# A change to a kernel

A Trainium2 kernel in raw Bass. Each change is traced through the code before it is run; then its result is given, and at the end why.

## The inputs

From the reference program:

~~~python
kernel_name = 'mk_adaln_ffn_d1_seqx_r2_6d4edf'
~~~

The reference program's inputs, by name, type and shape:

~~~text
x: float32 [2, 2048, 512]
cond_64: float32 [2, 64]
mask_BxS_bf1: bool [2, 2048]
L0_cond_g_norm: float32 [512]
L0_cond_Wq: float32 [512, 1024]
L0_cond_Wkv: float32 [512, 128]
L0_cond_q_scale: float32 [64]
L0_cond_k_scale: float32 [64]
L0_cond_null_attn_bias: float32 [16]
L0_cond_w0: float32 [1, 512]
L0_cond_b0: float32 [512]
L0_cond_g0: float32 [512]
L0_cond_w1: float32 [512, 512]
L0_cond_b1: float32 [512]
L0_cond_g1: float32 [512]
L0_cond_w2: float32 [512, 16]
L0_cond_b2: float32 [16]
L0_cond_Wout: float32 [1024, 512]
L0_cond_g_out: float32 [512]
L0_ffn_packed_weight: int32 [65536]
L0_ffn_weight_scale: float32 [1]
L0_ffn_bias: float32 [512]
~~~

## The kernel

This version passes the check below. Parts that the changes do not touch are left out, as marked.

~~~python
from contextlib import ExitStack
import concourse.bass as bass
from concourse import mybir
from concourse.alu_op_type import AluOpType as ALU
F32 = mybir.dt.float32
F16 = mybir.dt.float16
BF16 = mybir.dt.bfloat16
I32 = mybir.dt.int32
U8 = mybir.dt.uint8
ACT = mybir.ActivationFunctionType
AX = mybir.AxisListType
P = 128
B = 2
S = 2048
D = 512
H = 16
DH = 64
KC = D // P
# ... lines 19 to 25 stand in the diff
WSCALE = 64.0
UNIT = 64.0
SCORE = 8.0 / UNIT ** 2
# ... lines 29 to 31 left out
TABW = LEAD + S
TW = S + P
ROUND = 1.5 * 2.0 ** 23
PAIRS = [(i, q) for i in range(NB) for q in range(2 * i + 2)]
# ... lines 36 to 38 left out
WORK = 16448
# ... lines 40 to 44 left out
def skewed(eng, n, stages):
    top = max(lag for _, lag in stages)
    top += top % 2
    def step(s, known):
        for stage, lag in stages:
            if not known or 0 <= s - lag < n:
                yield stage, lag
    for s in range(top):
        for stage, lag in step(s, True):
            stage(s - lag, (s - lag) % 2)
    with eng.Fori(0, (n - top) // 2) as i:
        for u in range(2):
            for stage, lag in step(0, False):
                stage(i * 2 + (top + u - lag), (u - lag) % 2)
    for s in range(n, n + top):
        for stage, lag in step(s, True):
            stage(s - lag, (s - lag) % 2)
def build(nc, x, cond, mask, g_norm, Wq, Wkv, q_scale, k_scale, null_bias, w0, b0, g0, w1, b1, g1,
          w2, b2, Wout, g_out, packed, w_scale, f_bias, out):
    table = nc.dram_tensor("bias_table", (H, TABW), F32, kind="Internal").ap()
    with ExitStack() as ctx:
        def sb(name, shape, dt):
            return ctx.enter_context(nc.sbuf_tensor(name, shape, dt))
        def sem(name):
            return ctx.enter_context(nc.semaphore(name))
        ps = ctx.enter_context(nc.psum_tensor("ps", [P, 8, 512], F32))
        ident = sb("ident", [P, P], F32)
        ident16 = sb("ident16", [P, P], F16)
        identb = sb("identb", [P, P], BF16)
        flip = sb("flip", [P, P], F32)
        flip16 = sb("flip16", [P, P], F16)
# ... lines 76 to 82 stand in the diff
        ternT = sb("ternT", [P, KC, D], BF16)
        gout_b = sb("gout_b", [P, D], F32)
        fbias_b = sb("fbias_b", [P, D], F32)
        dequant = sb("dequant", [P, 1], F32)
# ... lines 87 to 93 stand in the diff
        qo = sb("qo", [P, H, S // 2], F32)
        qT = qo[:, :, :].bitcast(F16)
        o_all = qo[:, :, :].rearrange("p h (t d) -> p h t d", d=DH)
        kT = sb("kT", [P, 2, S], F16)
        vals = sb("vals", [P, NT, VS], F16)
        p_null = sb("p_null", [P, NT, H], F32)
        tab = sb("tab", [P, 2 * TW], F32)
        work = sb("work", [P, WORK], F32)
        cursor = [0]
        def carve(region, *shape):
            n = 1
            for s in shape:
                n *= s
            a = region[:, cursor[0]:cursor[0] + n]
            cursor[0] += n
            if len(shape) == 2:
                return a.rearrange("p (a b) -> p a b", a=shape[0])
            if len(shape) == 3:
                return a.rearrange("p (a b c) -> p a b c", a=shape[0], b=shape[1])
            return a
        x_in, x_re = (work[:, WORK - k * D:WORK - (k - 2) * D].rearrange("p (u d) -> p u d", u=2) for k in (2, 4))
        xn = carve(work, 2, D)
        xT = carve(work, 2, KC * P).bitcast(F16).rearrange("p u (a c r) -> p u a c r", a=2, r=P)
        q_sb = carve(work, 2, PROJ + 1)
        v_mask = carve(work, 2, VW)
# ... lines 119 to 125 left out
        cursor[0] = 0
# ... lines 127 to 140 left out
        rinv = sb("rinv", [P, 2, H + 1], F32)
        sn_part = sb("sn_part", [P, H], F32)
        sn = sb("sn", [P, 2, H], F32)
        denom = sb("denom", [P, 2, 4], F32)
        rec = sb("rec", [P, 2, 4], F32)
        cursor[0] = 0
# ... lines 147 to 156 left out
        cursor[0] = 11328
# ... lines 158 to 165 left out
        cursor[0] = 0
        w1_sb = carve(flat, KC, D)
        w2_sb = carve(flat, KC, H)
        w0_b, b0_b, g0_b, b1_b, g1_b = (carve(flat, D) for _ in range(5))
        hid = carve(flat, 2, 2, D)
        hid_n = carve(flat, 2, D)
        hid_g = carve(flat, 2, 2, D)
        hid_s = carve(flat, 2, 2, D)
        hidT = carve(flat, 2, 2, D).rearrange("p l u (c r) -> p l u c r", c=KC)
        bias_t = carve(flat, TABW)[0:H, :]
        assert cursor[0] <= H * S // 2
        cursor[0] = 11328 - 7 * D
        packed_sb = carve(work, D).bitcast(I32)
# ... lines 179 to 189 stand in the diff
        m_ve = sb("m_ve", [P, 2, 2, 1], F32)
        m_rstd = sb("m_rstd", [P, 2, 2, 1], F32)
        b2_c = sb("b2_c", [H, 1], F32)
# ... lines 193 to 201 left out
        nk_w = sb("nk_w", [P, DH], F32)
        nk_ss = sb("nk_ss", [P, 1], F32)
# ... lines 204 to 217 stand in the diff
             for l in range(2)]
        bias_row, bias_chain, bias_done, shift_mm, null_shift_ok, table_stored = (sem(n) for n in (
            "bias_row", "bias_chain", "bias_done", "shift_mm", "null_shift_ok", "table_stored"))
        x_ld, c_xr, c_out = ([sem(f"{n}{u}") for u in range(2)] for n in ("x_ld", "c_xr", "c_out"))
        b_st, b_mv, b_ve, b_rstd, b_xn, b_xT, b_xTh, b_xTl, b_proj, b_qc, b_sq, b_ss, b_ssm, b_rinv = (
# ... lines 223 to 230 stand in the diff
        low_dve, low_pool, b_vh, b_snp = (sem(n) for n in ("low_dve", "low_pool", "b_vh", "b_snp"))
        c_high, c_low, c_T, c_Tc, c_z, c_st, c_mv, c_ve, c_rstd, c_zn, c_y, c_am, c_amx, c_rec, c_as, c_rs = (
            sem(n) for n in ("c_high", "c_low", "c_T", "c_Tc", "c_z", "c_st", "c_mv", "c_ve", "c_rstd", "c_zn",
                             "c_y", "c_am", "c_amx", "c_rec", "c_as", "c_rs"))
        c_y1, c_y2, c_yq, c_yT, c_yTc, c_f, c_xb, c_fin = (sem(n) for n in (
            "c_y1", "c_y2", "c_yq", "c_yT", "c_yTc", "c_f", "c_xb", "c_fin"))
        CB = 2 * NP
# ... lines 238 to 246 stand in the diff
        def _(sp):
            sp.sem_inc(tab_ld, 16)
            def bc(a):
                return a.partition_broadcast(P)
            sp.dma_start(packed_sb, packed.rearrange("(p n) -> p n", n=D)).then_inc(ld_tern, 16)
            for dst, src in ((w0_b, w0[0, :]), (b0_b, b0), (g0_b, g0), (b1_b, b1), (g1_b, g1),
                             (nb_b[:, :], null_bias), (qs_b[:, :], q_scale), (qk_scale[:, :], k_scale),
                             (nk_b[:, :], cond[0, :]), (ws_b[:, :], w_scale)):
                sp.dma_start(dst, bc(src)).then_inc(ld_mlp, 16)
            sp.dma_start(gn[:, :], g_norm.rearrange("(c p) -> p c", p=P),
                         allow_slow_non_contiguous=True).then_inc(ld_gain, 16)
            sp.dma_start(w1_sb, w1.rearrange("(c p) n -> p c n", p=P)).then_inc(ld_mlp, 16)
# ... lines 259 to 267 stand in the diff
            for n in range(2):
                sp.dma_start(wout_in[n].rearrange("p (c n) -> p c n", c=KC),
                             Wout[n * D:(n + 1) * D, :].rearrange("(c p) n -> p c n", p=P)).then_inc(ld_out, 16)
            sp.dma_start(gout_b[:, :], bc(g_out)).then_inc(ld_out, 16)
            sp.dma_start(fbias_b[:, :], bc(f_bias)).then_inc(ld_out, 16)
            with sp.Fori(0, B) as b:
                def load_x(t, u):
                    sp.wait_ge(b_xn, NT * b + t + 1)
                    alone(sp)
                    sp.dma_start(x_in[:, u, :], x[b, bass.ds(t * P, P), :]).then_inc(x_ld[u], 16)
                skewed(sp, NT, [(load_x, 0)])
                sp.wait_ge(table_stored, 16)
                with sp.Fori(0, H // 2) as h2:
                    for u in range(2):
                        h = h2 * 2 + u
                        sp.wait_ge(biased, (b * H + h - 1) * NP + CB)
                        sp.wait_ge(tab_ld, 16 * (b * H + h) + 16)
                        alone(sp)
                        src = bass.AP(table.tensor, h * TABW + 1, [[1, P], [1, TW]])
                        sp.dma_start(tab[:, u * TW:(u + 1) * TW], src).then_inc(tab_ld, 16)
                sp.wait_ge(expd, (b + 1) * H * NP)
                alone(sp)
                def reload_x(t, u):
                    sp.wait_ge(c_xb, NT * b + t + 1)
                    alone(sp)
                    sp.dma_start(x_re[:, u, :], x[b, bass.ds(t * P, P), :]).then_inc(c_xr[u], 16)
                skewed(sp, NT, [(reload_x, 0)])
        @block.gpsimd
        def _(pool):
# ... lines 297 to 308 left out
            pool.tensor_copy(ident16[:, :], ident[:, :]).then_inc(consts, 1)
# ... lines 310 to 317 left out
            pool.wait_ge(null_done, 1)
            pool.tensor_tensor(nk_r[:, :], nk_sm[:, :], minus_half[:, 0:1], ALU.pow).then_inc(null_rs, 1)
            def m_power(layer):
                def f(t, u):
                    s = M[layer]
                    pool.wait_ge(s["ve"], t + 1)
                    pool.wait_ge(s["n"], t + 1)
                    pool.tensor_tensor(m_rstd[:, layer, u, :], m_ve[:, layer, u, :], minus_half[:, 0:1],
                                       ALU.pow).then_inc(s["rstd"], 1)
                return f
            def m_gain(layer):
                def f(t, u):
                    s = M[layer]
                    pool.wait_ge(s["n"], t + 1 + 2)
                    pool.wait_ge(s["s"], t + 1)
# ... lines 333 to 340 stand in the diff
                    pool.tensor_tensor(rstd[:, u, :], ve[:, u, :], minus_half[:, 0:1],
                                       ALU.pow).then_inc(b_rstd, 1)
                def b_length(t, u):
                    pool.wait_ge(b_ssm, NT * b + t + 1)
                    pool.tensor_tensor(rinv[:, u, :], ssm[:, u, :], minus_half[:, :],
                                       ALU.pow).then_inc(b_rinv, 1)
                def b_low(t, u):
                    pool.wait_ge(b_hi, 2 * (NT * b + t + 1))
                    pool.tensor_tensor(qhl[:, u, :, DH:P],
                                       qn[:, u, 0:H * DH].rearrange("p (h d) -> p h d", d=DH),
                                       qhl[:, u, :, 0:DH], ALU.subtract).then_inc(b_lo, 1)
                    pool.tensor_tensor(khl[:, u, 2:4, :],
                                       kn[:, u, :].unsqueeze(1).to_broadcast([P, 2, DH]),
                                       khl[:, u, 0:2, :], ALU.subtract).then_inc(b_lo, 1)
                skewed(pool, NT, [(b_low, 4), (b_length, 3), (b_power, 0)])
                def low_part(h, k):
# ... lines 357 to 361 left out
                    pool.tensor_tensor(low[:, k % LRING, :, c0:512], probs[:, r, :, c0:512], high[:, r, :, c0:512],
                                       ALU.subtract).then_inc(low_pool, 1)
                pool.wait_ge(b_pn, NT * (b + 1) + 2)
# ... lines 365 to 378 left out
                def c_gain(t, u):
                    pool.wait_ge(c_zn, NT * b + t + 1 + 2)
                    pool.wait_ge(c_y1, NT * b + t + 1)
                    pool.tensor_tensor(y[:, u, :], zn, gout_b[:, :], ALU.mult).then_inc(c_y, 1)
                def c_resid(t, u):
                    pool.wait_ge(c_xr[u], 8 * (NT * b + t - u) + 16)
                    pool.wait_ge(c_fin, NT * b + t + 1)
                    pool.tensor_tensor(xb[:, u, :], x_re[:, u, :], fbias_b[:, :], ALU.add).then_inc(c_xb, 1)
                skewed(pool, NT, [(c_power, 3), (o_lows, 0), (c_gain, 3), (c_resid, 6)])
        @block.scalar
        def _(act):
# ... lines 390 to 397 left out
            def m_copy(layer):
                def f(t, u):
                    s = M[layer]
# ... lines 401 to 403 left out
                             ).then_inc(s["Tc"], 1)
                return f
# ... lines 406 to 412 stand in the diff
                    act.activation(wo_parts[:, 0, n, bass.ds(t * WO_PIECE, WO_PIECE)],
                                   wout_in[n][:, bass.ds(t * WO_PIECE, WO_PIECE)], ACT.Copy,
# ... lines 415 to 417 left out
            act.sem_inc(M[0]["s"], 2)
            act.sem_inc(M[1]["s"], 2)
            act.sem_inc(M[0]["Tc"], 1)
            act.sem_inc(M[1]["Tc"], 1)
            act.sem_inc(b_qc, 3)
            act.sem_inc(b_ca, 1)
            act.sem_inc(b_pn, 2)
# ... lines 425 to 427 left out
            act.wait_ge(w_gain, 1)
# ... lines 429 to 431 left out
            with act.Fori(0, B) as b:
                def b_xt(t, u):
# ... lines 434 to 436 left out
                    act.copy(xT[:, u, 0, :, :], ps[:, 0, :].rearrange("p (c r) -> p c r", c=KC)
                             ).then_inc(b_xTh, 1)
                def b_q(t, u):
# ... lines 440 to 446 stand in the diff
                    g = NT * b + t
                    act.wait_ge(b_qc, 3 * g + 3 + 3)
                    act.wait_ge(b_ss, g + 1)
                    act.activation(sq, q_sb[:, u, 0:QKW], ACT.Square).then_inc(b_sq, 1)
                def b_high(t, u):
                    g = NT * b + t
                    act.wait_ge(b_qn, g + 1 + 2)
                    act.wait_ge(b_turned, g + 1)
                    act.copy(qhl[:, u, :, 0:DH],
                             qn[:, u, 0:H * DH].rearrange("p (h d) -> p h d", d=DH)).then_inc(b_hi, 1)
                    act.wait_ge(b_kn, g + 1)
                    act.copy(khl[:, u, 0:2, :], kn[:, u, :].unsqueeze(1).to_broadcast([P, 2, DH])
                             ).then_inc(b_hi, 1)
                def b_turn(t, u):
                    g = NT * b + t
                    act.wait_ge(b_turned, g + 1 + 2)
                    act.wait_ge(table_stored, 16)
                    act.copy(qT[:, 0:8, bass.ds(t * P, P)],
                             ps[:, 4, :].bitcast(F16).rearrange("p (h r) -> p h r", r=P)).then_inc(b_ca, 1)
                def b_null(t, u):
                    g = NT * b + t
# ... lines 468 to 474 stand in the diff
                    act.wait_ge(biased, n + 1 + CB)
                    act.activation(probs[:, k % RING, :, c0:512], probs[:, k % RING, :, c0:512], ACT.Exp
                                   ).then_inc(expd, 1)
                def null_part(h, i):
                    n = (b * H + h) * NB + i
                    act.wait_ge(o_added, n + 1)
                    for s in range(4):
                        last = act.activation(null_tmp[:, i % 2, s * VW:(s + 1) * VW], null_v[:, :], ACT.Copy,
                                              scale=p_null[:, 4 * i + s, bass.ds(h, 1)])
                    last.then_inc(null_ready, 1)
                def store_o(h, i):
# ... lines 486 to 488 left out
                    for s in range(4):
                        last = act.activation(o_all[:, bass.ds(h, 1), 4 * i + s, :].squeeze(1),
                                              o_sum[:, i % 2, s, :], ACT.Copy, scale=rec[:, i % 2, s:s + 1])
                    last.then_inc(o_stored, 1)
# ... lines 493 to 507 left out
                def o_highs(t, u):
                    act.wait_ge(c_T, NT * b + t + 1)
                    act.copy(o_hl[:, u, 0, :].rearrange("p (h d) -> p h d", d=DH),
                             o_all[:, :, bass.ds(t, 1), :].squeeze(2)).then_inc(c_high, 1)
                def c_turn(t, u):
                    g = NT * b + t
                    for a in range(2):
                        act.wait_ge(c_T, g + 1 + 2)
                        act.wait_ge(c_z, g + 1)
                        act.copy(oT[:, u, a, :, :],
                                 ps[:, a, :].bitcast(F16).rearrange("p (c r) -> p c r", r=P)).then_inc(c_Tc, 1)
# ... lines 519 to 524 left out
                def store(t, u):
                    act.wait_ge(c_fin, NT * b + t + 1 + 2)
                    act.dma_start(out[b, bass.ds(t * P, P), :], o_fin[:, u, :]).then_inc(c_out[u], 16)
                skewed(act, NT, [(o_highs, 0), (c_turn, 1), (c_yturn, 5), (store, 8)])
            for u in range(2):
                act.wait_ge(c_out[u], 16 * (B * NT // 2) + 16)
        @block.vector
# ... lines 532 to 538 stand in the diff
                dve.tensor_scalar(tern_i[:, s, :], packed_sb, 2 * s, 3, ALU.logical_shift_right,
                                  ALU.bitwise_and).then_inc(tern_chain, 1)
            dve.wait_ge(tern_chain, KC)
            dve.tensor_scalar(tern, tern_i, 1.0, None, ALU.subtract).then_inc(tern_ready, 1)
            dve.wait_ge(ld_mlp, 16 * 14)
            dve.tensor_tensor(qk_scale[:, :], qk_scale[:, :], qs_b[:, :], ALU.mult).then_inc(setup_chain, 1)
            dve.tensor_tensor(nk_w[:, :], nk_b[:, :], nk_b[:, :], ALU.mult).then_inc(setup_chain, 1)
            dve.wait_ge(setup_chain, 2)
            dve.tensor_reduce(qk_abs[:, :], qk_scale[:, :], AX.X, ALU.max, apply_absolute_value=True
                              ).then_inc(setup_chain, 1)
            dve.tensor_reduce(nk_ss[:, :], nk_w[:, :], AX.X, ALU.add).then_inc(setup_chain, 1)
            dve.wait_ge(setup_chain, 4)
            dve.tensor_scalar(nk_sm[:, :], nk_ss[:, :], 1e-24, UNIT ** -2, ALU.max, ALU.mult
                              ).then_inc(null_done, 1)
            dve.wait_ge(consts, 12)
# ... lines 554 to 567 stand in the diff
                                ps[:, 4 + k, :].bitcast(BF16).rearrange("p (c n) -> p c n", c=2)
                                ).then_inc(tern_copied, 1)
            dve.tensor_scalar(dequant[:, :], ws_b[:, :], 1.0 / 127.0, None, ALU.mult).then_inc(setup_chain, 1)
            dve.wait_ge(ld_gain, 16)
            dve.tensor_scalar(gn_piece[:, :].rearrange("p (c n) -> p c n", c=KC),
                              gn[:, :].unsqueeze(2).to_broadcast([P, KC, NT // KC]), WSCALE, None, ALU.mult
                              ).then_inc(w_gain, 1)
            def w_low(t, u):
                dve.wait_ge(w_gain, 1)
                dve.wait_ge(ld_proj, 16 * 3)
# ... lines 578 to 584 stand in the diff
                dve.wait_ge(wo_high, 2 * t + 2)
                for n in range(2):
                    dve.scalar_tensor_tensor(out=wo_parts[:, 1, n, bass.ds(t * WO_PIECE, WO_PIECE)],
                                             in0=wout_in[n][:, bass.ds(t * WO_PIECE, WO_PIECE)],
# ... lines 589 to 594 stand in the diff
                    if layer == 0:
                        dve.scalar_tensor_tensor(out=hid[:, 0, u, :], in0=w0_b,
                                                 scalar=pos[:, bass.ds(t, 1)], in1=b0_b,
                                                 op0=ALU.mult, op1=ALU.add).then_inc(s["h"], 1)
                        dve.wait_ge(s["h"], t + 1)
                    else:
                        dve.wait_ge(M[0]["mm"], t + 1 + 2)
                        dve.tensor_tensor(hid[:, 1, u, :], ps[:, 2 + u, :], b1_b, ALU.add).then_inc(s["h"], 1)
                        dve.wait_ge(s["h"], t + 1 + 2)
                    dve.bn_stats(m_stats[:, layer, :], hid[:, layer, u, :]).then_inc(s["st"], 1)
                    dve.wait_ge(s["st"], t + 1)
                    alone(dve)
                    dve.bn_aggr(m_mv[:, layer, u, :], m_stats[:, layer, :]).then_inc(s["mv"], 1)
                    dve.wait_ge(s["mv"], t + 1)
                    dve.tensor_scalar(m_ve[:, layer, u, :], m_mv[:, layer, u, 1:2], EPS, None, ALU.add
                                      ).then_inc(s["ve"], 1)
                return f
            def m_norm(layer):
                def f(t, u):
                    s = M[layer]
                    dve.wait_ge(s["rstd"], t + 1)
                    dve.wait_ge(s["g"], t + 1)
                    dve.tensor_scalar(hid_n[:, layer, :], hid[:, layer, u, :], m_mv[:, layer, u, 0:1],
                                      m_rstd[:, layer, u, :], ALU.subtract, ALU.mult).then_inc(s["n"], 1)
                return f
            def m_bias(t, u):
# ... lines 621 to 627 stand in the diff
            dve.tensor_tensor(bmax2[:, :], bmax[:, :], nb_c[:, :], ALU.max).then_inc(bias_chain, 1)
            dve.wait_ge(bias_chain, 2)
            dve.scalar_tensor_tensor(out=bmax[:, :], in0=qk_abs[0:H, :], scalar=8.0, in1=bmax2[:, :],
                                     op0=ALU.mult, op1=ALU.add).then_inc(bias_chain, 1)
            dve.wait_ge(bias_chain, 3)
            dve.tensor_scalar(shift[:, :], bmax[:, :], -1.0, HEADROOM, ALU.mult, ALU.add).then_inc(bias_chain, 1)
            dve.wait_ge(bias_chain, 4)
            dve.tensor_scalar(diag[:, :], ident[0:H, 0:H], shift[:, 0:1], None, ALU.mult).then_inc(bias_chain, 1)
            dve.tensor_scalar(bias_t[:, LEAD:TABW], bias_t[:, LEAD:TABW], shift[:, 0:1], None, ALU.add
                              ).then_inc(bias_done, 1)
            dve.wait_ge(shift_mm, 1)
            dve.tensor_tensor(null_shift[:, :], ps[:, 7, 0:H], nb_b[:, :], ALU.add).then_inc(null_shift_ok, 1)
            dve.wait_ge(ld_mask, 16)
            dve.tensor_scalar(maskf[:, :], mask8[:, :], 1.0 / WSCALE, None, ALU.mult).then_inc(setup_chain, 1)
            with dve.Fori(0, B) as b:
                dve.memset(q_sb[:, :, PROJ:PROJ + 1], WSCALE).then_inc(ones_set, 1)
                dve.wait_ge(ones_set, b + 1)
                def b_stat(t, u):
# ... lines 646 to 652 left out
                    dve.tensor_scalar(ve[:, u, :], mv[:, u, 1:2], EPS, None, ALU.add).then_inc(b_ve, 1)
                def b_norm(t, u):
# ... lines 655 to 657 left out
                    dve.tensor_scalar(xn[:, u, :], x_in[:, u, :], mv[:, u, 0:1], rstd[:, u, :],
                                      ALU.subtract, ALU.mult).then_inc(b_xn, 1)
                def b_xlow(t, u):
                    g = NT * b + t
                    dve.wait_ge(b_xTh, g + 1)
                    dve.tensor_tensor(xT[:, u, 1, :, :], ps[:, 0, :].rearrange("p (c r) -> p c r", c=KC),
                                      xT[:, u, 0, :, :], ALU.subtract).then_inc(b_xTl, 1)
                def b_sum(t, u):
                    g = NT * b + t
                    dve.wait_ge(b_sq, g + 1)
                    dve.tensor_reduce(ss[:, u, :], sq.rearrange("p (h d) -> p h d", d=DH), AX.X, ALU.add
                                      ).then_inc(b_ss, 1)
                    dve.wait_ge(b_ss, g + 1 + 1)
                    dve.tensor_scalar(ssm[:, u, :], ss[:, u, :], 1e-24 * WSCALE ** 2, UNIT ** -2, ALU.max,
                                      ALU.mult).then_inc(b_ssm, 1)
                def b_unit(t, u):
# ... lines 674 to 680 stand in the diff
                    dve.tensor_tensor(qn[:, u, :].rearrange("p (h d) -> p h d", d=DH),
                                      q_sb[:, u, 0:QKW].rearrange("p (h d) -> p h d", d=DH),
                                      rinv[:, u, :].unsqueeze(2).to_broadcast([P, H + 1, DH]), ALU.mult
                                      ).then_inc(b_qn, 1)
# ... lines 685 to 690 stand in the diff
                    dve.wait_ge(table_stored, 16)
                    dve.tensor_copy(vals[:, bass.ds(t, 1), 0:DH].squeeze(1), ps[:, 6, 2 * P:2 * P + DH]
                                    ).then_inc(b_vh, 1)
                    dve.tensor_copy(qT[:, 8:16, bass.ds(t * P, P)],
                                    ps[:, 5, :].bitcast(F16).rearrange("p (h r) -> p h r", r=P)
                                    ).then_inc(b_cd, 1)
                    dve.tensor_copy(kT[:, :, bass.ds(t * P, P)],
                                    ps[:, 6, 0:2 * P].rearrange("p (a r) -> p a r", r=P)
                                    ).then_inc(b_cd, 1)
                    dve.tensor_copy(vals[:, bass.ds(t, 1), 2 * DH:VS].squeeze(1),
                                    ps[:, 6, 2 * P + DH:2 * P + VW]).then_inc(b_cd, 1)
# ... lines 702 to 720 stand in the diff
                    c0 = 256 if k in LASTS else 0
                    if k == 0:
                        dve.wait_ge(tab_ld, 16 * (b * H + h + 1) + 16)
# ... lines 724 to 726 left out
                    t_ap = tab[:, bass.ds((h % 2) * TW + (512 * i - 256 * q + c0), 2 * P)]
                    t_ap = bass.AP(t_ap.tensor, t_ap.offset, [t_ap.ap[0], [P, 2], [1, 512 - c0]])
                    dve.scalar_tensor_tensor(out=dst, in0=ps[:, 2 * (k % 2):2 * (k % 2) + 2, c0:512],
                                             scalar=SCORE, in1=t_ap, op0=ALU.mult, op1=ALU.add
                                             ).then_inc(biased, 1)
                def low_part(h, k):
# ... lines 733 to 737 left out
                    dve.tensor_tensor(low[:, k % LRING, :, c0:512], probs[:, r, :, c0:512], high[:, r, :, c0:512],
                                      ALU.subtract).then_inc(low_dve, 1)
                def drain(h, i):
                    n = (b * H + h) * NB + i
                    last = PAIRS.index((i, 2 * i + 1))
                    z = 4 + 2 * (i % 2)
                    dve.wait_ge(pv_done, (b * H + h) * NP + last + 1 + RING)
# ... lines 745 to 750 left out
                    dve.tensor_tensor(denom[:, i % 2, :].rearrange("p (z s) -> p z s", z=2), acc[:, :, :, 2 * DH],
                                      null[:, :, :, DH], ALU.add).then_inc(o_den, 1)
# ... lines 753 to 757 left out
                    dve.tensor_tensor(total, acc[:, :, :, 0:DH], part, ALU.add).then_inc(o_added, 1)
# ... lines 759 to 784 left out
                def c_norm(t, u):
# ... lines 786 to 788 left out
                    dve.tensor_scalar(zn, ps[:, 2 + u, :], mv[:, u, 0:1], rstd[:, u, :],
                                      ALU.subtract, ALU.mult).then_inc(c_zn, 1)
                def c_quant(t, u):
# ... lines 792 to 802 left out
                    dve.tensor_scalar(ascale[:, :], arec[:, :], 127.0, None, ALU.mult).then_inc(c_as, 1)
# ... lines 804 to 807 left out
                    dve.tensor_scalar(y2, y1, -128.0, ROUND, ALU.max, ALU.add).then_inc(c_y2, 1)
                    dve.wait_ge(c_y2, g + 1)
                    dve.wait_ge(c_yT, g + 1)
                    dve.tensor_scalar(yq[:, u, :], y2, ROUND, None, ALU.subtract).then_inc(c_yq, 1)
                def c_final(t, u):
# ... lines 813 to 817 left out
                    dve.scalar_tensor_tensor(out=o_fin[:, u, :], in0=ps[:, 5 + u, :],
                                             scalar=rowscale[:, bass.ds(t, 1)], in1=xb[:, u, :],
                                             op0=ALU.mult, op1=ALU.add).then_inc(c_fin, 1)
                skewed(dve, NT, [(c_stat, 3), (c_final, 7), (c_quant, 4), (c_norm, 3)])
        @block.tensor
        def _(pe):
            for s, n in ((M[0]["T"], 2), (M[1]["T"], 2), (M[0]["mm"], 2), (M[1]["mm"], 2), (b_xT, 2),
                         (b_proj, 6), (b_turned, 2), (pv_done, RING), (c_T, 2), (c_z, 2), (c_yT, 2), (c_f, 2)):
# ... lines 826 to 828 left out
            for c in range(KC):
                for s in range(KC):
# ... lines 831 to 841 stand in the diff
                    pe.wait_ge(s["s"], t + 1 + 2)
                    pe.wait_ge(s["Tc"], t + 1)
                    for c in range(KC):
                        last = pe.transpose(ps[:, layer, c * P:(c + 1) * P],
                                            hid_s[:, layer, u, c * P:(c + 1) * P], ident[:, :])
                    last.then_inc(s["T"], 1)
                return f
            def m_first(t, u):
                pe.wait_ge(M[0]["Tc"], t + 1 + 1)
                pe.wait_ge(M[1]["h"], t + 1)
                for c in range(KC):
                    last = pe.matmul(ps[:, 2 + u, :], hidT[:, 0, u, c, :], w1_sb[:, c, :], start=c == 0,
                                     stop=c == KC - 1)
                last.then_inc(M[0]["mm"], 1)
            def m_second(t, u):
                pe.wait_ge(M[1]["Tc"], t + 1 + 1)
                pe.wait_ge(bias_row, t + 1)
                for c in range(KC):
                    last = pe.matmul(ps[0:H, 4 + u, 0:P], w2_sb[:, c, :], hidT[:, 1, u, c, :], start=c == 0,
                                     stop=c == KC - 1)
                last.then_inc(M[1]["mm"], 1)
            pe.wait_ge(tern_copied, 2)
            skewed(pe, NT, [(m_turn(0), 3), (m_turn(1), 8), (m_second, 9), (m_first, 4)])
            pe.wait_ge(bias_chain, 5)
# ... lines 866 to 872 stand in the diff
                    pe.wait_ge(b_xn, g + 1 + 2)
                    pe.wait_ge(b_xTl, g + 1)
                    for c in range(KC):
                        last = pe.transpose(ps[:, 0, c * P:(c + 1) * P], xn[:, u, c * P:(c + 1) * P],
                                            ident[:, :])
                    last.then_inc(b_xT, 1)
# ... lines 879 to 890 stand in the diff
                    g = NT * b + t
                    pe.wait_ge(b_lo, 2 * g + 2 + 4)
                    pe.wait_ge(b_v, g + 1 + 2)
                    pe.wait_ge(b_ca, g + 1)
                    pe.wait_ge(b_cd, 4 * g + 1)
                    for h in range(H):
                        pe.transpose(ps[:, 4 + h // 8, :].bitcast(F16)[:, (h % 8) * P:(h % 8 + 1) * P],
                                     qhl[:, u, h, :], ident16[:, :])
                    for a in range(2):
                        pe.matmul(ps[:, 6, a * P:(a + 1) * P],
                                  khl[:, u, 2 * a:2 * a + 2, :].rearrange("p a d -> p (a d)"),
# ... lines 902 to 917 stand in the diff
                    n = (b * H + h) * NP + k
                    i, q = PAIRS[k]
                    c0 = 256 if k in LASTS else 0
                    pe.wait_ge(biased, n - 1 + CB)
                    for e in range(2):
                        for a in range(2):
                            j = 2 * q + 1 - e
                            last = pe.matmul(ps[:, 2 * (k % 2) + e, c0:512], kT[:, a, j * P:(j + 1) * P],
                                             qT[:, bass.ds(h, 1), 512 * i + c0:512 * i + 512].squeeze(1),
                                             start=a == 0, stop=a == 1)
                    last.then_inc(scored, 1)
                def weigh(h, k):
# ... lines 930 to 935 left out
                    for part, parts in enumerate((high, low)):
# ... lines 937 to 940 left out
                        for e in (1, 0):
                            j = 2 * q + 1 - e
                            for s in range(max(0, j - 4 * i), 4):
                                last = pe.matmul(
# ... lines 945 to 948 left out
                    last.then_inc(pv_done, 1)
# ... lines 950 to 961 left out
                def c_turn(t, u):
# ... lines 963 to 965 left out
                    for a in range(2):
                        for c in range(2 * KC):
                            last = pe.transpose(ps[:, a, :].bitcast(F16)[:, c * P:(c + 1) * P],
                                                o_hl[:, u, a, c * P:(c + 1) * P], ident16[:, :])
                    last.then_inc(c_T, 1)
                def c_project(t, u):
                    g = NT * b + t
                    pe.wait_ge(c_Tc, 2 * g + 2 + 1)
                    pe.wait_ge(c_zn, g + 1)
                    for k, (rows, cols) in enumerate(PASSES):
                        for c in range(2 * KC):
                            last = pe.matmul(ps[:, 2 + u, :], oT[:, u, rows, c, :], wout[:, cols, c, :],
                                             start=k == c == 0, stop=k == len(PASSES) - 1 and c == 2 * KC - 1)
                    last.then_inc(c_z, 1)
                def c_turn_y(t, u):
# ... lines 981 to 983 left out
                    for c in range(KC):
                        last = pe.transpose(ps[:, 4, 0:256].bitcast(BF16)[:, c * P:(c + 1) * P],
                                            yq[:, u, c * P:(c + 1) * P], identb[:, :])
                    last.then_inc(c_yT, 1)
                def c_ternary(t, u):
# ... lines 989 to 991 left out
                    for c in range(KC):
                        last = pe.matmul(ps[:, 5 + u, :], yT[:, u, c, :], ternT[:, c, :], start=c == 0,
# ... lines 994 to 1016 left out
~~~

## The check

Each version is built for the chip and then run in the instruction-level simulator with its race detector on. The run must end, and the outputs must be finite and agree with the reference within bounds. A version can fail by a data race, a semaphore race, a deadlock, NaN or inf, wrong values, a read of memory that it has not written, or a refusal by the build. The simulator fills memory that was never written with NaN and refuses most reads of bytes that still belong to an earlier tile.

## Change 1, to the kernel above

~~~diff
--- before.py
+++ after.py
@@ -19,7 +19,9 @@
 NT = S // P
 NB = S // 512
 QKW = H * DH + DH
-PROJ = QKW + DH
+V0 = QKW + H
+PROJ = V0 + DH
+REST = PROJ - H * DH
 VW = DH + 1
 VS = 2 * DH + 1
 EPS = 1e-5
@@ -76,7 +78,8 @@
         pos = sb("pos", [P, NT], F32)
         ones_h = sb("ones_h", [H, P], F32)
         minus_half = sb("minus_half", [P, H + 1], F32)
-        wqkv = sb("wqkv", [P, 2, KC, PROJ], F16)
+        wq = sb("wq", [P, 2, KC, H * DH], F16)
+        w_rest = sb("w_rest", [P, 2, KC, REST], F16)
         wout = sb("wout", [P, 2, 2 * KC, D], F16)
         gn = sb("gn", [P, KC], F32)
         gn_piece = sb("gn_piece", [P, NT], F32)
@@ -87,7 +90,6 @@
         qs_b = sb("qs_b", [P, DH], F32)
         qk_scale = sb("qk_scale", [P, DH], F32)
         null_v = sb("null_v", [P, VW], F32)
-        null_kT = sb("null_kT", [P, 2], F16)
         null_shift = sb("null_shift", [P, H], F32)
         mask8 = sb("mask8", [P, B * NT], U8)
         maskf = sb("maskf", [P, B * NT], F32)
@@ -179,11 +181,15 @@
         tern_i = carve(work, KC, D).bitcast(I32)
         tern = carve(work, KC, D // 2).bitcast(BF16)
         cursor[0] = 0
-        wqkv_in = carve(work, KC * PROJ)
+        wq_in = carve(work, KC * H * DH)
+        wkv_in = carve(work, KC, 2 * DH)
         wout_in = [carve(work, KC * D), None]
+        w_null = carve(work, NT * H // KC)
+        w_gained = carve(work, KC, REST)
         assert cursor[0] <= 11328 - 7 * D
         cursor[0] = 11328
         wout_in[1] = carve(work, KC * D)
+        null_prod = carve(work, 2, H * DH // KC)
         assert cursor[0] <= WORK - 4 * D
         m_stats = sb("m_stats", [P, 2, 6], F32)
         m_mv = sb("m_mv", [P, 2, 2, 2], F32)
@@ -204,14 +210,13 @@
         nk_sm = sb("nk_sm", [P, 1], F32)
         nk_r = sb("nk_r", [P, 1], F32)
         nk_n = sb("nk_n", [P, DH], F32)
-        nk_hl = sb("nk_hl", [P, 4, DH], F16)
         ld_mlp, ld_gain, ld_tern, ld_proj, ld_out, ld_mask = (sem(n) for n in (
             "ld_mlp", "ld_gain", "ld_tern", "ld_proj", "ld_out", "ld_mask"))
         consts = sem("consts")
         tern_chain, tern_ready, tern_turned, tern_copied = (sem(n) for n in (
             "tern_chain", "tern_ready", "tern_turned", "tern_copied"))
-        setup_chain, null_done, null_rs, null_turned = (sem(n) for n in (
-            "setup_chain", "null_done", "null_rs", "null_turned"))
+        setup_chain, null_done, null_rs, wn_prod, wn_sum, rest_chain, rest_done = (sem(n) for n in (
+            "setup_chain", "null_done", "null_rs", "wn_prod", "wn_sum", "rest_chain", "rest_done"))
         w_gain, wq_high, wq_low, wo_high, wo_low = (sem(n) for n in (
             "w_gain", "wq_high", "wq_low", "wo_high", "wo_low"))
         M = [{n: sem(f"m{l}_{n}") for n in ("h", "st", "mv", "ve", "rstd", "n", "g", "s", "T", "Tc", "mm")}
@@ -223,8 +228,8 @@
             sem(n) for n in ("b_st", "b_mv", "b_ve", "b_rstd", "b_xn", "b_xT", "b_xTh", "b_xTl",
                              "b_proj", "b_qc", "b_sq", "b_ss", "b_ssm", "b_rinv"))
         ones_set = sem("ones_set")
-        b_qn, b_kn, b_v, b_hi, b_lo, b_turned, b_ca, b_cd, b_sn, b_snd, b_pn = (sem(n) for n in (
-            "b_qn", "b_kn", "b_v", "b_hi", "b_lo", "b_turned", "b_ca", "b_cd", "b_sn", "b_snd", "b_pn"))
+        b_qn, b_kn, b_v, b_hi, b_lo, b_turned, b_ca, b_cd, b_snd, b_pn = (sem(n) for n in (
+            "b_qn", "b_kn", "b_v", "b_hi", "b_lo", "b_turned", "b_ca", "b_cd", "b_snd", "b_pn"))
         tab_ld, scored, biased, expd, pv_done, null_ready, o_low, o_added, o_den, o_rec, o_stored = (
             sem(n) for n in ("tab_ld", "scored", "biased", "expd", "pv_done", "null_ready", "o_low",
                              "o_added", "o_den", "o_rec", "o_stored"))
@@ -238,9 +243,9 @@
         passed = sem("passed")
         def alone(eng):
             eng.sem_inc(passed, 1)
-        WQ_PIECE = KC * PROJ // NT
+        WQ_PIECE = KC * H * DH // NT
         WO_PIECE = KC * D // NT
-        wq_parts = wqkv[:, :, :, :].rearrange("p a c n -> p a (c n)")
+        wq_parts = wq[:, :, :, :].rearrange("p a c n -> p a (c n)")
         wo_parts = wout[:, :, :, :].rearrange("p a (z c) n -> p a z (c n)", z=2)
         block = ctx.enter_context(nc.Block())
         @block.sync
@@ -259,9 +264,8 @@
             sp.dma_start(w2_sb, w2.rearrange("(c p) n -> p c n", p=P)).then_inc(ld_mlp, 16)
             sp.dma_start(b2_c[:, :], b2.rearrange("(p o) -> p o", o=1)).then_inc(ld_mlp, 16)
             sp.dma_start(nb_c[:, :], null_bias.rearrange("(p o) -> p o", o=1)).then_inc(ld_mlp, 16)
-            w_in = wqkv_in.rearrange("p (c n) -> p c n", c=KC)
-            sp.dma_start(w_in[:, :, 0:H * DH], Wq.rearrange("(c p) n -> p c n", p=P)).then_inc(ld_proj, 16)
-            sp.dma_start(w_in[:, :, H * DH:PROJ], Wkv.rearrange("(c p) n -> p c n", p=P)).then_inc(ld_proj, 16)
+            sp.dma_start(wq_in.rearrange("p (c n) -> p c n", c=KC), Wq.rearrange("(c p) n -> p c n", p=P)).then_inc(ld_proj, 16)
+            sp.dma_start(wkv_in, Wkv.rearrange("(c p) n -> p c n", p=P)).then_inc(ld_proj, 16)
             sp.dma_start(null_v[:, 0:DH], bc(cond[1, :])).then_inc(ld_proj, 16)
             sp.dma_start(mask8[:, :], mask.rearrange("b (t p) -> p (b t)", p=P),
                          allow_slow_non_contiguous=True).then_inc(ld_mask, 16)
@@ -333,8 +337,29 @@
                     pool.tensor_tensor(hid_g[:, layer, u, :], hid_n[:, layer, :], (g0_b, g1_b)[layer],
                                        ALU.mult).then_inc(s["g"], 1)
                 return f
+            def null_weigh(t, u):
+                pool.wait_ge(ld_proj, 16 * 3)
+                pool.wait_ge(setup_chain, 5)
+                pool.wait_ge(wn_sum, t + 1)
+                pool.tensor_tensor(null_prod[:, u, :].rearrange("p (h d) -> p h d", d=DH),
+                                   wq_in[:, bass.ds(t * WQ_PIECE, WQ_PIECE)].rearrange("p (h d) -> p h d", d=DH),
+                                   nk_n[:, :].unsqueeze(1).to_broadcast([P, WQ_PIECE // DH, DH]), ALU.mult
+                                   ).then_inc(wn_prod, 1)
             pool.wait_ge(ld_mlp, 16 * 14)
-            skewed(pool, NT, [(m_power(0), 0), (m_gain(0), 1), (m_power(1), 5), (m_gain(1), 6)])
+            skewed(pool, NT, [(m_power(0), 0), (m_gain(0), 1), (m_power(1), 5), (m_gain(1), 6), (null_weigh, 7)])
+            pool.wait_ge(wn_sum, NT + 2)
+            pool.wait_ge(w_gain, 1)
+            gain = gn_piece[:, :].rearrange("p (c n) -> p c n", c=KC)[:, :, 0:1]
+            for to, src in ((w_gained[:, :, 0:DH], wkv_in[:, :, 0:DH]),
+                            (w_gained[:, :, DH:DH + H], w_null.rearrange("p (c h) -> p c h", c=KC)),
+                            (w_gained[:, :, DH + H:REST], wkv_in[:, :, DH:2 * DH])):
+                pool.tensor_tensor(to, src, gain.to_broadcast([P, KC, src.shape[2]]), ALU.mult
+                                   ).then_inc(rest_chain, 1)
+            pool.wait_ge(rest_chain, 3)
+            pool.tensor_copy(w_rest[:, 0, :, :], w_gained).then_inc(rest_chain, 1)
+            pool.wait_ge(rest_chain, 4)
+            pool.tensor_tensor(w_rest[:, 1, :, :], w_gained, w_rest[:, 0, :, :], ALU.subtract
+                               ).then_inc(rest_done, 1)
             with pool.Fori(0, B) as b:
                 def b_power(t, u):
                     pool.wait_ge(b_ve, NT * b + t + 1)
@@ -406,7 +431,7 @@
             def w_high(t, u):
                 act.wait_ge(ld_proj, 16 * 3)
                 act.activation(wq_parts[:, 0, bass.ds(t * WQ_PIECE, WQ_PIECE)],
-                               wqkv_in[:, bass.ds(t * WQ_PIECE, WQ_PIECE)], ACT.Copy,
+                               wq_in[:, bass.ds(t * WQ_PIECE, WQ_PIECE)], ACT.Copy,
                                scale=gn_piece[:, bass.ds(t, 1)]).then_inc(wq_high, 1)
                 act.wait_ge(ld_out, 16 * 4)
                 for n in range(2):
@@ -440,7 +465,8 @@
                     g = NT * b + t
                     act.wait_ge(b_v, g + 1)
                     act.wait_ge(b_qn, g + 1)
-                    for n, w in enumerate((512, 512, PROJ - 1024)):
+                    act.wait_ge(b_snp, g + 1)
+                    for n, w in enumerate((512, 512, REST)):
                         act.wait_ge(b_proj, 3 * g + n + 1 + 6)
                         act.copy(q_sb[:, u, 512 * n:512 * n + w], ps[:, 1 + n, 0:w]).then_inc(b_qc, 1)
                 def b_square(t, u):
@@ -468,7 +494,7 @@
                     act.wait_ge(b_snd, g + 1 + 1)
                     act.activation(p_null[:, bass.ds(t, 1), :].squeeze(1), sn[:, u, :], ACT.Exp
                                    ).then_inc(b_pn, 1)
-                skewed(act, NT, [(b_high, 4), (b_q, 3), (b_xt, 2), (b_square, 3), (b_turn, 5), (b_null, 7)])
+                skewed(act, NT, [(b_q, 3), (b_xt, 2), (b_high, 4), (b_square, 3), (b_turn, 5), (b_null, 5)])
                 def exps(h, k):
                     n = (b * H + h) * NP + k
                     c0 = 256 if k in LASTS else 0
@@ -532,7 +558,7 @@
         def _(dve):
             for s, n in ((M[0]["n"], 2), (M[1]["n"], 2), (b_xn, 2), (b_v, 2), (b_qn, 2), (b_ss, 1),
                          (b_cd, 1), (b_xTl, 1), (b_snd, 1), (biased, CB), (o_added, 2), (c_y1, 2), (c_fin, 2),
-                         (c_zn, 2), (c_yq, 1), (M[1]["h"], 2), (bias_row, 2)):
+                         (c_zn, 2), (c_yq, 1), (M[1]["h"], 2), (bias_row, 2), (b_snp, 2), (wn_sum, 2)):
                 dve.sem_inc(s, n)
             dve.wait_ge(ld_tern, 16)
             for s in range(KC):
@@ -554,14 +580,6 @@
             dve.wait_ge(null_rs, 1)
             dve.scalar_tensor_tensor(out=nk_n[:, :], in0=nk_b[:, :], scalar=nk_r[:, 0:1],
                                      in1=qk_scale[:, :], op0=ALU.mult, op1=ALU.mult).then_inc(setup_chain, 1)
-            dve.wait_ge(setup_chain, 5)
-            two = nk_n[:, :].unsqueeze(1).to_broadcast([P, 2, DH])
-            dve.tensor_copy(nk_hl[:, 0:2, :], two).then_inc(setup_chain, 1)
-            dve.wait_ge(setup_chain, 6)
-            dve.tensor_tensor(nk_hl[:, 2:4, :], two, nk_hl[:, 0:2, :], ALU.subtract).then_inc(setup_chain, 1)
-            dve.wait_ge(null_turned, 1)
-            dve.tensor_copy(null_kT[:, :], ps[:, 6, :].bitcast(F16).rearrange("p (a r) -> p a r", r=P)
-                            [:, 0:2, 0:1].squeeze(2)).then_inc(setup_chain, 1)
             dve.wait_ge(tern_turned, 1)
             for k in range(2):
                 dve.tensor_copy(ternT[:, 2 * k:2 * k + 2, :],
@@ -578,7 +596,7 @@
                 dve.wait_ge(ld_out, 16 * 4)
                 dve.wait_ge(wq_high, t + 1)
                 dve.scalar_tensor_tensor(out=wq_parts[:, 1, bass.ds(t * WQ_PIECE, WQ_PIECE)],
-                                         in0=wqkv_in[:, bass.ds(t * WQ_PIECE, WQ_PIECE)],
+                                         in0=wq_in[:, bass.ds(t * WQ_PIECE, WQ_PIECE)],
                                          scalar=gn_piece[:, bass.ds(t, 1)],
                                          in1=wq_parts[:, 0, bass.ds(t * WQ_PIECE, WQ_PIECE)],
                                          op0=ALU.mult, op1=ALU.subtract).then_inc(wq_low, 1)
@@ -589,6 +607,11 @@
                                              scalar=WSCALE,
                                              in1=wo_parts[:, 0, n, bass.ds(t * WO_PIECE, WO_PIECE)],
                                              op0=ALU.mult, op1=ALU.subtract).then_inc(wo_low, 1)
+            def null_sum(t, u):
+                dve.wait_ge(wn_prod, t + 1)
+                dve.tensor_reduce(w_null[:, bass.ds(t * (WQ_PIECE // DH), WQ_PIECE // DH)],
+                                  null_prod[:, u, :].rearrange("p (h d) -> p h d", d=DH), AX.X, ALU.add
+                                  ).then_inc(wn_sum, 1)
             def m_hidden(layer):
                 def f(t, u):
                     s = M[layer]
@@ -621,7 +644,7 @@
                 dve.wait_ge(M[1]["mm"], t + 1 + 2)
                 dve.tensor_scalar(bias_t[:, bass.ds(t * P + LEAD, P)], ps[0:H, 4 + u, 0:P], b2_c[:, 0:1], None,
                                   ALU.add).then_inc(bias_row, 1)
-            skewed(dve, NT, [(m_norm(0), 1), (m_norm(1), 6), (m_hidden(0), 0), (m_hidden(1), 5), (m_bias, 10), (w_low, 7)])
+            skewed(dve, NT, [(m_norm(0), 1), (m_norm(1), 6), (m_hidden(0), 0), (m_hidden(1), 5), (m_bias, 10), (w_low, 7), (null_sum, 8)])
             dve.wait_ge(bias_row, NT + 2)
             dve.tensor_reduce(bmax[:, :], bias_t[:, LEAD:TABW], AX.X, ALU.max).then_inc(bias_chain, 1)
             dve.wait_ge(bias_chain, 1)
@@ -674,7 +697,7 @@
                     g = NT * b + t
                     dve.wait_ge(b_qc, 3 * g + 3 + 3)
                     dve.wait_ge(b_turned, g + 1)
-                    dve.tensor_scalar(v_mask[:, u, :], q_sb[:, u, QKW:PROJ + 1],
+                    dve.tensor_scalar(v_mask[:, u, :], q_sb[:, u, V0:PROJ + 1],
                                       maskf[:, bass.ds(g, 1)], None, ALU.mult).then_inc(b_v, 1)
                     dve.wait_ge(b_rinv, g + 1)
                     dve.wait_ge(b_lo, 2 * g + 2)
@@ -685,6 +708,14 @@
                     dve.wait_ge(b_qn, g + 1 + 2)
                     dve.tensor_tensor(kn[:, u, :], qn[:, u, H * DH:QKW], qk_scale[:, :], ALU.mult
                                       ).then_inc(b_kn, 1)
+                    dve.wait_ge(b_snd, g + 1)
+                    dve.tensor_tensor(sn_part[:, :], q_sb[:, u, QKW:V0], rinv[:, u, 0:H], ALU.mult
+                                      ).then_inc(b_snp, 1)
+                    dve.wait_ge(b_snp, g + 1 + 2)
+                    dve.wait_ge(b_pn, g + 1)
+                    dve.scalar_tensor_tensor(out=sn[:, u, :], in0=sn_part[:, :], scalar=SCORE,
+                                             in1=null_shift[:, :], op0=ALU.mult, op1=ALU.add
+                                             ).then_inc(b_snd, 1)
                 def b_turn(t, u):
                     g = NT * b + t
                     dve.wait_ge(b_turned, g + 1 + 2)
@@ -702,19 +733,7 @@
                     dve.wait_ge(b_vh, g + 1)
                     dve.tensor_tensor(vals[:, bass.ds(t, 1), DH:2 * DH].squeeze(1), ps[:, 6, 2 * P:2 * P + DH],
                                       vals[:, bass.ds(t, 1), 0:DH].squeeze(1), ALU.subtract).then_inc(b_cd, 1)
-                def b_null(t, u):
-                    g = NT * b + t
-                    dve.wait_ge(b_pn, g + 1)
-                    dve.wait_ge(b_sn, g + 1)
-                    both = ps[:, 7, 0:2 * H].rearrange("p (h a) -> p h a", a=2)
-                    dve.scalar_tensor_tensor(out=sn_part[:, :], in0=both[:, :, 0], scalar=SCORE,
-                                             in1=null_shift[:, :], op0=ALU.mult, op1=ALU.add
-                                             ).then_inc(b_snp, 1)
-                    dve.wait_ge(b_snp, g + 1)
-                    dve.scalar_tensor_tensor(out=sn[:, u, :], in0=both[:, :, 1], scalar=SCORE,
-                                             in1=sn_part[:, :], op0=ALU.mult, op1=ALU.add
-                                             ).then_inc(b_snd, 1)
-                skewed(dve, NT, [(b_unit, 4), (b_null, 7), (b_xlow, 2), (b_sum, 3), (b_turn, 5), (b_norm, 1), (b_stat, 0)])
+                skewed(dve, NT, [(b_unit, 4), (b_xlow, 2), (b_sum, 3), (b_turn, 5), (b_norm, 1), (b_stat, 0)])
                 def bias(h, k):
                     n = (b * H + h) * NP + k
                     i, q = PAIRS[k]
@@ -831,11 +850,6 @@
                     dst = ps[:, 4 + c // 2, :].bitcast(BF16)[:, (c % 2) * D + s * P:(c % 2) * D + (s + 1) * P]
                     last = pe.transpose(dst, tern[:, s, c * P:(c + 1) * P], identb[:, :])
             last.then_inc(tern_turned, 1)
-            pe.wait_ge(setup_chain, 7)
-            for a in range(2):
-                last = pe.transpose(ps[:, 6, :].bitcast(F16)[:, a * P:(a + 1) * P],
-                                    nk_hl[:, 2 * a:2 * a + 2, :].rearrange("p a d -> p (a d)"), ident16[:, :])
-            last.then_inc(null_turned, 1)
             def m_turn(layer):
                 def f(t, u):
                     s = M[layer]
@@ -866,7 +880,7 @@
             pe.matmul(ps[:, 7, 0:H], ones_h[:, :], diag[:, :], start=True, stop=True).then_inc(shift_mm, 1)
             pe.wait_ge(wq_low, NT)
             pe.wait_ge(wo_low, 2 * NT)
-            pe.wait_ge(setup_chain, 8)
+            pe.wait_ge(rest_done, 1)
             with pe.Fori(0, B) as b:
                 def b_turn_x(t, u):
                     g = NT * b + t
@@ -879,12 +893,12 @@
                 def b_project(t, u):
                     g = NT * b + t
                     pe.wait_ge(b_xTl, g + 1 + 1)
-                    for n, w in enumerate((512, 512, PROJ - 1024)):
+                    for n, w in enumerate((512, 512, REST)):
                         pe.wait_ge(b_qc, 3 * g + n + 1)
                         for k, (rows, cols) in enumerate(PASSES):
                             for c in range(KC):
-                                last = pe.matmul(ps[:, 1 + n, 0:w], xT[:, u, rows, c, :],
-                                                 wqkv[:, cols, c, 512 * n:512 * n + w],
+                                right = wq[:, cols, c, 512 * n:512 * n + w] if n < 2 else w_rest[:, cols, c, :]
+                                last = pe.matmul(ps[:, 1 + n, 0:w], xT[:, u, rows, c, :], right,
                                                  start=k == c == 0, stop=k == len(PASSES) - 1 and c == KC - 1)
                         last.then_inc(b_proj, 1)
                 def b_turn_q(t, u):
@@ -902,16 +916,7 @@
                                   flip16[:, :], start=True, stop=True)
                     pe.matmul(ps[:, 6, 2 * P:2 * P + VW], flip[:, :], v_mask[:, u, :], start=True, stop=True
                               ).then_inc(b_turned, 1)
-                def b_null_score(t, u):
-                    g = NT * b + t
-                    pe.wait_ge(b_ca, g + 1 + 1)
-                    pe.wait_ge(b_cd, 4 * g + 2 + 1)
-                    pe.wait_ge(b_snd, g + 1)
-                    for h in range(H):
-                        last = pe.matmul(ps[:, 7, 2 * h:2 * h + 2], qT[:, h, bass.ds(t * P, P)],
-                                         null_kT[:, :], start=True, stop=True)
-                    last.then_inc(b_sn, 1)
-                skewed(pe, NT, [(b_project, 3), (b_turn_x, 2), (b_turn_q, 5), (b_null_score, 6)])
+                skewed(pe, NT, [(b_project, 3), (b_turn_x, 2), (b_turn_q, 5)])
                 pe.wait_ge(b_cd, 4 * NT * (b + 1) + 1)
                 pe.wait_ge(b_pn, NT * (b + 1) + 2)
                 def score(h, k):
~~~

### Trace

1. The diff, in order.
 - Constants: V0 = 1088+16 = 1104, PROJ = 1168 (was 1152), REST = 144.
 - Weights: `wqkv` becomes `wq` and `w_rest`. `null_kT` and `nk_hl` go.
 - Staging in `work`: `wq_in`, `wkv_in`, `w_null`, `w_gained`, `null_prod`.
 - Semaphores: wn_prod, wn_sum, rest_chain and rest_done are new; null_turned and b_sn go. WQ_PIECE = 256.
 - SP: the two projection loads get new destinations.
 - Pool: `null_weigh`, then the chain that builds `w_rest`.
 - ACT: source name in `w_high`, extra wait on b_snp in `b_q`, new stage order, `b_null` at lag 5.
 - DVE: seeds b_snp 2 and wn_sum 2, drops the null-key split, adds `null_sum`, moves null scores into `b_unit`, drops `b_null`.
 - PE: drops the null transposes and `b_null_score`, waits on rest_done, reads `w_rest` for n = 2.

2. Does the staging fit? `wq_in` 0..4096, `wkv_in` 4096..4608, `wout_in[0]` 4608..6656, `w_null` 6656..6720, `w_gained` 6720..7296, against 7744. `wout_in[1]` 11328..13376, `null_prod` 13376..13888, against 14400. Both asserts hold. `x_in` starts at 15424 and does not touch `null_prod`. Weight storage grows by 18688-18432 = 256 bytes, less than what `nk_hl` and `null_kT` release.

3. Is the null weight indexed properly? Piece t covers columns 256t..256t+255 of (c n), so chunk c = t//4 and heads 4(t%4)..+3. `null_sum` writes `w_null` at 4t, which is c*16+h. Trip 0 gives 0..3, trip 7 gives 28..31 (chunk 1, heads 12..15), trip 15 gives 60..63. The view `"p (c h)"` agrees.

4. Do the setup handshakes progress? wn_sum is seeded 2. `null_weigh(0)` and (1) need 1 and 2; (2) needs 3, which `null_sum(0)` supplies after wn_prod 1. Trip 15 needs 16, reached after `null_sum(13)`. Pool's final wait is 18 = 16+2. Two `null_prod` slots match the seed. `nk_n` is the fifth setup_chain increment, and Pool waits for 5. DVE's removed waits on null_turned leave no dangling consumer, and PE no longer waits for 7 or 8. No cycle.

5. Is `w_rest` written before PE reads it? rest_chain 3 covers the three products (widths 64, 16, 64 = 144), 4 covers the high half, and rest_done covers the low half. PE waits rest_done 1. Operands are SBUF, legal for Pool. Column order k, null, v matches QKW = 1088 and V0 = 1104 once n = 2 lands at q_sb 1024..1167. Closed.

6. Main-loop null scores. b_snd is seeded 1: `b_unit` at g waits g+1, so the previous `sn_part` reader is done. b_snp is seeded 2; DVE waits g+3 after its write. b_pn is seeded 2; at g = 2 the wait for 3 means ACT has read `sn[:, 0]` of g = 0. ACT `b_q` at g waits b_snp g+1, the read of q_sb by g-2. At g = 31 that is 32, supplied by g = 29. `rinv` is rewritten by Pool only after b_ssm, which DVE raises after the b_snp wait of two trips earlier. The scale also agrees: WSCALE is in both the product and the norm, so it cancels.

7. Does the ACT/DVE order deadlock? At step s ACT `b_q(s-3)` needs `b_unit(s-5)`, issued by DVE one step earlier; that one needs `b_null(s-7)`, from ACT step s-2. `b_high(s-4)` needs `b_unit(s-4)`, the first DVE stage of step s, whose q_sb copies come from ACT step s-1. `b_xlow(s-2)` needs `b_xt(s-2)`, which follows `b_q(s-3)`, whose projections are PE's first stage. It progresses.

8. Which main-loop buffers share columns with the new staging? `cursor[0]` starts at 0: `xn` 0..1024, `xT` 1024..2048, then `q_sb = carve(work, 2, PROJ + 1)` takes 2*1169 columns, 2048..4386. Hence q_sb slot 1 overlaps `wkv_in` (4096..4608) in 4096..4385. Who writes there first? ACT copies wait for b_proj, which follows PE's rest_done, so those close. DVE writes too: `dve.memset(q_sb[:, :, PROJ:PROJ + 1], WSCALE)`. Slot 1's column is 2048+1169+1168 = 4385, column 289 of `wkv_in`: chunk c = 2, n = 33.

9. Who reads column 4385? Pool's first product reads `wkv_in[:, :, 0:DH]`, which contains n = 33, after `wn_sum` 18 and `w_gain`. Is DVE ordered behind it? DVE's last wait on Pool in the skewed setup is wn_prod for `null_sum(15)`, which precedes that product in Pool's stream. Afterwards DVE waits on bias_row, bias_chain, `shift_mm`, `ld_mask`, and then runs the memset. `shift_mm` comes from a PE matmul placed before `pe.wait_ge(rest_done, 1)`; PE had waited for bias_chain 5, a DVE increment. `ld_mask` is a load raised early. None of these carries rest_chain or rest_done. The memset and Pool's read therefore have no edge in either direction.

10. Does the preceding design close this? Previously the readers of the whole staging tile were ACT `w_high`, whose wq_high DVE waits for, and DVE itself. The new Pool reader has no matching wait on DVE. The slot 0 column, 2048+1168 = 3216, lies in `wq_in`, whose Pool readers are covered by wn_prod. `xn` by DVE also lies in `wq_in` and closes the same way. Only column 4385 is open. Per the Trainium skill's architecture overview, engines run in parallel and synchronize only through semaphores, so a likely head start for Pool is no ordering.

11. Weighing. In practice DVE performs a reduction over the bias table and several chained operations before the memset, so Pool will probably have read the right bytes and values would come out correct. The missing edge stands on every schedule, though, and a detector that follows semaphores should report it. Lines 119 to 125 (other carves) are left out and do not change q_sb's place. No deadlock, layout or value fault was found. The forecast is a data race between the q_sb memset on DVE and Pool's read of `wkv_in`.

Verdict before the run: it fails with a data race (chance of passing: 12 in 100).

### Result

The version failed with a data race.

~~~text
RaceCondition: Single-core race (core 0)
WRITE(work) without proper synchronization with prior op READ(work) which is Pool instruction #99, but this WRITE is only synchronized with Pool instructions through #98.
Prior Instruction I-473 :  PL TensorTensor wait:S[w_gain]>=1 out=[dt.float32@work_set+6720:[[16448, 128], [144, 4], [1, 64]]] in=[dt.float32@work_set+4096:[[16448, 128], [128, 4], [1, 64]], dt.float32@gn_piece_set:[[16, 128], [4, 4], [0, 64]]] op=AluOpType.mult  update:S[rest_chain]++1
Current Instruction I-3019 : DVE Memset out=[dt.float32@work_set+3216:[[16448, 128], [1169, 2]]] mode=Const constant=1115684864  update:S[ones_set]++1
~~~

## Trying a fix

Steps 8 to 10 found this fault. Their slot 1 column 4385 is the second of the Memset's two columns (3216, step 1169), and the Pool read I-473 at `work_set+4096` covers it. DVE is synchronized only through Pool #98, so it needs a wait on Pool. `rest_done` before the loop covers the whole chain over the staging.

~~~diff
--- before.py
+++ after.py
@@ -663,4 +663,5 @@
             dve.wait_ge(ld_mask, 16)
             dve.tensor_scalar(maskf[:, :], mask8[:, :], 1.0 / WSCALE, None, ALU.mult).then_inc(setup_chain, 1)
+            dve.wait_ge(rest_done, 1)
             with dve.Fori(0, B) as b:
                 dve.memset(q_sb[:, :, PROJ:PROJ + 1], WSCALE).then_inc(ones_set, 1)
~~~

Pool raises `rest_done` once, after its waits for `rest_chain` 3 and 4, so the memset follows every read of `wkv_in`. No cycle arises: Pool's chain needs `wn_sum` 18 and `w_gain`, both raised by DVE before the new wait, and PE's `shift_mm` comes before its own wait. No count or space changes. The remaining risk is a fault in the main loop or in left-out carves that the first report hid. Chance of passing: 87 in 100.

The patched version passed the check.

The run confirms that the one wait on `rest_done` removes the race and starts no deadlock; the patched version was not run on a chip. It cures the fault with somewhat more order than column 4385 needs: `dve.wait_ge(rest_chain, 1)` at the same line would cover the product that reads it. Given up is the overlap of DVE's loop start with the rest of Pool's `w_rest` chain. The change itself stays whole.

## Why change 1 failed

Only semaphores order engines; the rule is in the Trainium skill's architecture overview. Before the change the readers of the staged projection weights were ACT's `w_high` and DVE's own `w_low`. DVE's wait on `wq_high` covered the first, and its own waits on `bias_chain`, raised by DVE instructions after `w_low`, the second, so no wait on Pool was needed.

The result on a chip could be wrong: an early memset puts 64.0 over a `Wkv` element before Pool reads it. Not run.

The trace in hindsight. The forecast was right, and steps 8 and 9 decided it. Step 10's "Only column 4385 is open" rests partly on left-out lines, since the carves after `v_mask` are not printed. The failing run confirms the pair. The patched version passed, so the check reports no other once DVE waits on `rest_done`; that wait covers Pool's whole chain, so the pass does not show that the one column was the only open one. Step 11's "will probably have read the right bytes" is, for a chip, a timing guess that neither run tests. The message does settle that a probable head start does not count as ordering.

To carry over. When a change gives a staging region a new reader on another engine, list every later buffer carved over those columns, small memsets included, and find for each first writer on another engine than the reader a semaphore wait, its own or through a chain of engines, that covers the new reader.
